# A change to a kernel

A Trainium2 kernel in Tile. Each change is traced through the code before it is run; then its result is given, and at the end why.

## The inputs

The reference program's inputs, by name, type and shape:

~~~text
x: float32 [1875, 256]
src: int32 [31875]
dst: int32 [31875]
edge_attr_32: float32 [31875, 32]
edge_type_8: int32 [31875]
edge_weight: float32 [31875]
L0_gnn_W1: float32 [4, 256, 256]
L0_gnn_b1: float32 [4, 256]
L0_gnn_W2: float32 [4, 256, 256]
L0_gnn_b2: float32 [4, 256]
L0_gnn_eW: float32 [4, 32, 256]
L0_gnn_eb: float32 [4, 256]
L0_gnn_eps: float32 [4]
L0_gnn_gamma: float32 [4, 256]
L0_gnn_beta: float32 [4, 256]
L0_ffn_attention_mask: float32 [8, 1, 1, 256]
L0_ffn_wr: float32 [256, 1]
L0_ffn_br: float32 [1]
L0_ffn_w1: float32 [256, 1024]
L0_ffn_b1: float32 [1024]
L0_ffn_w2: float32 [1024, 256]
L0_ffn_b2: float32 [256]
L1_gnn_W: float32 [8, 256, 256]
L1_gnn_attn_src: float32 [8, 32]
L1_gnn_attn_dst: float32 [8, 32]
L1_ffn_gate_w: float32 [256, 8]
L1_ffn_gate_b: float32 [8]
L1_ffn_w1: float32 [8, 256, 1024]
L1_ffn_b1: float32 [8, 1024]
L1_ffn_w2: float32 [8, 1024, 256]
L1_ffn_b2: float32 [8, 256]
L2_gnn_W1: float32 [256, 256]
L2_gnn_b1: float32 [256]
L2_gnn_W2: float32 [256, 256]
L2_gnn_b2: float32 [256]
L2_ffn_Wr: float32 [256, 8]
L2_ffn_br: float32 [8]
L2_ffn_ln_g: float32 [8, 256]
L2_ffn_ln_b: float32 [8, 256]
L2_ffn_W1: float32 [8, 256, 1024]
L2_ffn_b1: float32 [8, 1024]
L2_ffn_W2: float32 [8, 1024, 256]
L2_ffn_b2: float32 [8, 256]
L3_gnn_W: float32 [256, 256]
L3_gnn_b: float32 [256]
L3_ffn_gate_w: float32 [256, 16]
L3_ffn_gate_b: float32 [16]
L3_ffn_w1: float32 [16, 256, 512]
L3_ffn_b1: float32 [16, 512]
L3_ffn_w2: float32 [16, 512, 256]
L3_ffn_b2: float32 [16, 256]
L3_ffn_gamma: float32 [256]
L3_ffn_beta: float32 [256]
~~~

## The kernel

This version passes the check below. Parts that the changes do not touch are left out, as marked.

~~~python
from contextlib import ExitStack
import numpy as np
import concourse.bass as bass
import concourse.tile as tile
from concourse import mybir
from concourse._compat import with_exitstack
F32 = mybir.dt.float32
I32 = mybir.dt.int32
AF = mybir.ActivationFunctionType
ALU = mybir.AluOpType
AX = mybir.AxisListType
PSUM = bass.MemoryType.PSUM
DRAM = bass.MemoryType.DRAM
P = 128
N = 1875
NT = 15
NP = NT * P
E = 31875
ET = 250
EP = ET * P
D = 256
KD = D // P
ED = 32
NCHAIN = 3
TR = NP + P
CH = 3
NCH = NT // CH
CW = CH * P
EG = 10
R, H, HD = 8, 8, 32
CAP = 293
# ... lines 32 to 34 left out
WT = 18
WLAST = 12
WIN = [WT] * (NT - 1) + [WLAST]
WCOL = sum(WIN)
WG = 7
SL = 256
SH = SL // P
def most_tiles(e, k=2):
    return (k * N + e * (SL - 1)) // SL
def bcast(ap, n):
    return bass.AP(tensor=ap.tensor, offset=ap.offset, ap=[[0, P], [1, n]])
def by_tile(ap):
    return ap.rearrange("(t p) d -> p t d", p=P)
class Net:
    def __init__(self, ctx, tc, a, out):
# ... lines 50 to 55 stand in the diff
        self.x = const.tile([P, NT, D], F32, name="x")
        nc.sync.dma_start(self.x, by_tile(a["x"]))
        idx = {}
        for n in ("src", "dst", "edge_type_8"):
            idx[n] = const.tile([P, ET], I32, name=f"{n}_i")
            nc.scalar.dma_start(idx[n], a[n])
        self.wt = const.tile([P, ET], F32, name="wt")
        nc.scalar.dma_start(self.wt, a["edge_weight"])
        jp = const.tile([P, P], F32, name="jp")
        nc.gpsimd.iota(jp, pattern=[[1, P]], base=0, channel_multiplier=-1,
                       allow_small_or_imprecise_dtypes=True)
        self.ident = const.tile([P, P], F32, name="ident")
        nc.vector.tensor_scalar(self.ident, jp, 0.0, None, op0=ALU.is_equal)
        self.before = const.tile([P, P], F32, name="before")
        nc.vector.tensor_scalar(self.before, jp, 0.0, None, op0=ALU.is_lt)
# ... lines 71 to 74 left out
        self.zeros = const.tile([P, 272], F32, name="zeros")
# ... lines 76 to 79 left out
        self.pcol = const.tile([P, 1], F32, name="pcol")
        nc.gpsimd.iota(self.pcol, pattern=[[0, 1]], base=0, channel_multiplier=1,
                       allow_small_or_imprecise_dtypes=True)
        self.rank = const.tile([P, 16], F32, name="rank")
        nc.gpsimd.iota(self.rank, pattern=[[1, 16]], base=-100, channel_multiplier=0,
                       allow_small_or_imprecise_dtypes=True)
        self.steps = const.tile([P, 64], F32, name="steps")
        nc.gpsimd.iota(self.steps, pattern=[[1, 64]], base=0, channel_multiplier=0,
                       allow_small_or_imprecise_dtypes=True)
        self.token = const.tile([P, NT], F32, name="token")
        nc.gpsimd.iota(self.token, pattern=[[P, NT]], base=0, channel_multiplier=1,
                       allow_small_or_imprecise_dtypes=True)
        self.valid = const.tile([P, NT], F32, name="valid")
        nc.vector.tensor_scalar(self.valid, self.token, float(N), None, op0=ALU.is_lt)
# ... lines 94 to 105 left out
    def plan(self):
# ... lines 107 to 110 left out
        with tc.tile_pool(name="pl", bufs=1) as sb, tc.tile_pool(
            name="plp", bufs=2, space=PSUM
        ) as ps:
            cols = sb.tile([P, 5, ET], F32, name="cols")
# ... lines 115 to 119 left out
            rows = sb.tile([half, 2, 5, P], F32, name="rows")
# ... lines 121 to 155 left out
            nc.vector.tensor_scalar(self.starts[:, 0:NT - 1], st[:, 0:NT - 1], float(EP - P * WT),
                                    None, op0=ALU.min)
            nc.vector.tensor_scalar(self.starts[:, NT - 1:NT], st[:, NT - 1:NT],
                                    float(EP - P * WLAST), None, op0=ALU.min)
    def windows(self):
        nc, tc, a = self.nc, self.tc, self.a
        one = self.wpool
# ... lines 163 to 165 left out
        self.wtype = one.tile([P, WCOL], F32, name="w_type")
        self.wwt = one.tile([P, WCOL], F32, name="w_wt")
        self.wfirst = one.tile([P, WCOL], F32, name="w_first")
        self.wlast = one.tile([P, WCOL], F32, name="w_last")
# ... lines 170 to 176 stand in the diff
            first = sb.tile([P, NT, WT], F32, name="firstnode")
            nc.gpsimd.iota(first, pattern=[[P, NT], [0, WT]], base=0, channel_multiplier=0,
                           allow_small_or_imprecise_dtypes=True)
            first = first.rearrange("p t j -> p (t j)")
            groups = [list(range(g, min(g + WG, NT))) for g in range(0, NT, WG)]
            starts = []
            for t in range(NT):
                starts.append(nc.values_load(
                    self.starts[0:1, t:t + 1], engines=[mybir.EngineType.SP], min_val=0,
                    max_val=EP - P * WIN[t],
                    skip_runtime_bounds_check_because="counts of edges, held to the range"))
            for ts in groups:
                n = sum(WIN[t] for t in ts)
                c0 = ts[0] * WT
                w = sb.tile([n, 7, P], F32, name=f"rows{ts[0]}")
                for t in ts:
                    r = (t - ts[0]) * WT
                    nc.sync.dma_start(
                        w[r:r + WIN[t], 0:5, :],
                        self.lin[:, bass.ds(starts[t], P * WIN[t])].rearrange(
# ... lines 197 to 203 left out
                for i, out in enumerate((self.wsrc, self.wtsrc, self.wdst, self.wtype, self.wwt,
                                         self.wfirst, self.wlast)):
                    pt = ps.tile([P, n], F32, name="wcol")
                    nc.tensor.transpose(pt, w[:, i, :], self.ident[:n, :n])
                    if i == 2:
# ... lines 209 to 224 stand in the diff
            self.layer1_ffn()
            self.degrees()
            self.fast_layer2_gnn()
            self.layer2_ffn()
# ... lines 229 to 231 left out
    def slow(self):
        self.first_edges()
        self.prepare_experts()
# ... lines 235 to 243 left out
    def store(self):
        full = N // P
# ... lines 246 to 254 left out
    def norm_rows(self, out, x, sb):
# ... lines 256 to 264 left out
        nc.vector.tensor_scalar(out, x, mv[:, 0:1], rs, op0=ALU.subtract, op1=ALU.mult)
# ... lines 266 to 271 left out
    def fast_layer0_gnn(self):
        nc, tc, a = self.nc, self.tc, self.a
        with ExitStack() as ctx:
            one = ctx.enter_context(tc.tile_pool(name="q1", bufs=1))
            wp = ctx.enter_context(tc.tile_pool(name="qw", bufs=2))
            ys = [one.tile([P, NT, D], F32, name=f"y{i}") for i in range(2)]
            h = one.tile([P, NT, D], F32, name="hres")
            tables = [self.dram.tile([NP, D], F32, name=f"qt{l}") for l in range(4)]
            pools = {
                "g": ctx.enter_context(tc.tile_pool(name="qg", bufs=10)),
                "m": ctx.enter_context(tc.tile_pool(name="qm", bufs=4)),
                "s": ctx.enter_context(tc.tile_pool(name="qs", bufs=12)),
                "e": ctx.enter_context(tc.tile_pool(name="qe", bufs=2)),
                "pe": ctx.enter_context(tc.tile_pool(name="qp", bufs=1, space=PSUM)),
                "pa": ctx.enter_context(tc.tile_pool(name="qa", bufs=2, space=PSUM)),
                "mm": ctx.enter_context(tc.tile_pool(name="qx", bufs=2, space=PSUM)),
            }
            ebs = []
            for l in range(4):
                ebs.append(self.vector_row(one, a["L0_gnn_eb"][l], f"eb{l}"))
            with tc.tile_pool(name="qn", bufs=1) as sb:
                self.layernorm(ys[0], self.x, sb)
                t0 = sb.tile([P, NT, D], F32, name="tab0")
# ... lines 295 to 305 stand in the diff
            "w2": self.weight(wp, a["L0_gnn_W2"][l], "w2"),
            "b1": self.vector_col(wp, a["L0_gnn_b1"][l], D, "b1"),
            "b2": self.vector_row(wp, a["L0_gnn_b2"][l], "b2"),
            "eps": self.vector_row(wp, a["L0_gnn_eps"][l:l + 1], "eps", 1),
            "gam": self.vector_row(wp, a["L0_gnn_gamma"][nxt], "gam"),
            "bet": self.vector_row(wp, a["L0_gnn_beta"][nxt], "bet"),
        }
        nc.vector.tensor_scalar(w["eps"], w["eps"], 1.0, None, op0=ALU.add)
# ... lines 314 to 320 stand in the diff
                tiles = list(range(u, min(u + 8, WIN[t])))
                pes, gs = {}, {}
                for j in tiles:
                    i, v = j % 4, (j - u) // 4
                    if v == 0:
                        gs[i] = pools["g"].tile([P, 2, D], F32, name="g")
                        pes[i] = pools["pe"].tile([P, 2, D], F32, name=f"pe{i}")
                    self.gather(gs[i][:, v, :], tables[l], self.wsrc[:, t * WT + j:t * WT + j + 1])
                    nc.tensor.matmul(pes[i][:, v, :], self.attr[i * ED:(i + 1) * ED, t, j // 4, :],
                                     ew[i * ED:(i + 1) * ED, :], start=True, stop=True)
                for i in sorted(gs):
                    js = [j for j in tiles if j % 4 == i]
                    k = len(js)
                    m = pools["m"].tile([P, 2, width], F32, name="m")
# ... lines 335 to 344 stand in the diff
                                         stop=done == WIN[t] - 1)
                        done += 1
            self.fast_gine_node(l, t, acc, y, y_next, h, tables, ebs, w, pools)
    def fast_gine_node(self, l, t, acc, y, y_next, h, tables, ebs, w, pools):
        nc = self.nc
        sb, ps = pools["e"], pools["mm"]
        if l == 0:
            nc.vector.tensor_scalar(self.deg[:, t:t + 1], acc[:, D:D + 1], 1.0, None, op0=ALU.add)
        z = sb.tile([P, D], F32, name="z")
        nc.vector.scalar_tensor_tensor(z, y[:, t, :], w["eps"], acc[:, :D], op0=ALU.mult,
# ... lines 355 to 379 left out
        else:
            row = sb.tile([P, D], F32, name="row")
            nc.vector.tensor_tensor(row, o, ebs[l + 1], ALU.add)
            nc.sync.dma_start(tables[l + 1][t * P:(t + 1) * P, :], row)
    def fast_layer1_gnn(self):
        nc, tc, a = self.nc, self.tc, self.a
        width = D + H
        table = self.dram.tile([R * NP, width], F32, name="rq_h")
        with ExitStack() as ctx:
            keep = ctx.enter_context(tc.tile_pool(name="rq0", bufs=1))
            adst = keep.tile([P, NT, R, H], F32, name="adst")
            with ExitStack() as c2:
# ... lines 392 to 401 left out
                xl = one.tile([P, NT, D], F32, name="xl")
# ... lines 403 to 425 left out
            with ExitStack() as c2:
                one = c2.enter_context(tc.tile_pool(name="rq3", bufs=1))
                pools = {
# ... lines 429 to 433 left out
                    "pa": c2.enter_context(tc.tile_pool(name="rqa", bufs=2, space=PSUM)),
# ... lines 435 to 441 left out
    def fast_attention(self, t, table, adst, hot, pools):
        nc = self.nc
        width = D + H
        n = WIN[t]
        c0 = t * WT
        sb, ps = pools["b"], pools["pt"]
# ... lines 448 to 509 left out
        acc = pools["pa"].tile([P, width], F32, name="acc")
# ... lines 511 to 524 left out
    def fast_gcn(self, pre, x, w_ap, b_ap, out):
        nc, tc = self.nc, self.tc
        table = self.dram.tile([NP, D], F32, name=f"{pre}u")
        with ExitStack() as ctx:
# ... lines 529 to 544 left out
            for t in range(NT):
                acc = ps.tile([P, D], F32, name="acc")
# ... lines 547 to 559 left out
        with tc.tile_pool(name="q2", bufs=1) as one:
# ... lines 561 to 569 left out
    def fast_layer3_gnn(self):
        nc, tc, a = self.nc, self.tc, self.a
        with tc.tile_pool(name="q3", bufs=1) as one:
            xl = one.tile([P, NT, D], F32, name="xl")
# ... lines 574 to 580 left out
    def first_edges(self):
        nc = self.nc
        self.put = self.const.tile([P, ET], I32, name="put")
        with self.tc.tile_pool(name="fe", bufs=3) as sb, self.tc.tile_pool(
            name="fep", bufs=3, space=PSUM
        ) as ps, self.tc.tile_pool(name="fe1", bufs=1) as one:
# ... lines 587 to 593 left out
            later = one.tile([P, ET], F32, name="later")
            nc.vector.tensor_scalar(later, cnt, 0.5, None, op0=ALU.is_gt)
            own = one.tile([P, 1], F32, name="own")
            nc.vector.tensor_scalar(own, self.pcol, float(NP), None, op0=ALU.add)
            off = one.tile([P, ET], F32, name="off")
            nc.vector.tensor_scalar(off, self.dstf, own, -1.0, op0=ALU.subtract, op1=ALU.mult)
            nc.vector.tensor_tensor(off, off, later, ALU.mult)
            nc.vector.tensor_tensor(self.put, off, self.dstf, ALU.add)
    def dst_row(self, k, ps):
        t = ps.tile([P, P], F32, name="dst_row")
        self.nc.tensor.transpose(t, self.dstf[:, k:k + 1].to_broadcast([P, P]), self.ident)
        return t
    def gather(self, out, table, at):
        self.nc.gpsimd.indirect_dma_start(
            out=out, out_offset=None, in_=table,
# ... lines 609 to 617 stand in the diff
            t = self.dram.tile([TR, width], F32, name=f"{name}{c}")
            self.nc.sync.dma_start(
                by_tile(t), self.zeros[:, None, :width].to_broadcast([P, TR // P, width]))
            out.append(t)
# ... lines 622 to 634 left out
    def layernorm(self, out, x, sb):
        nc = self.nc
        st = sb.tile([P, NT, 6], F32, name="ln_st")
        mv = sb.tile([P, NT, 2], F32, name="ln_mv")
        for t in range(NT):
            nc.vector.bn_stats(st[:, t, :], x[:, t, :])
            nc.vector.bn_aggr(mv[:, t, :], st[:, t, :])
        ve = sb.tile([P, NT], F32, name="ln_ve")
        nc.vector.tensor_scalar(ve, mv[:, :, 1], LN_EPS, None, op0=ALU.add)
        rs = sb.tile([P, NT], F32, name="ln_rs")
        self.rsqrt(rs, ve, sb)
        for t in range(NT):
            nc.vector.tensor_scalar(out[:, t, :], x[:, t, :], mv[:, t, 0:1], rs[:, t:t + 1],
                                    op0=ALU.subtract, op1=ALU.mult)
    def affine(self, x, g, b):
# ... lines 650 to 652 left out
    def transposed(self, out, x, ps, rows=NP):
        nc = self.nc
        for r0 in range(0, rows, CW):
# ... lines 656 to 666 left out
    def vector_row(self, sb, ap, name, n=D):
        t = sb.tile([P, n], F32, name=name)
        self.nc.sync.dma_start(t, bcast(ap, n))
        return t
# ... lines 671 to 679 left out
    def added_up(self, out, tabs, sb, width, first=None):
# ... lines 681 to 688 left out
    def gine(self, l, y, out, skip):
        nc, tc, a = self.nc, self.tc, self.a
        width = D + 1 if l == 0 else D
        table = self.dram.tile([NP, D], F32, name=f"gy{l}")
        nc.sync.dma_start(by_tile(table), y)
        tabs = self.tables(f"gs{l}_", width)
        with ExitStack() as ctx:
            one = ctx.enter_context(tc.tile_pool(name=f"gi{l}", bufs=1))
            ea = ctx.enter_context(tc.tile_pool(name=f"gea{l}", bufs=2))
# ... lines 698 to 700 left out
            ew = one.tile([ED + 1, D], F32, name="ew")
            nc.sync.dma_start(ew[0:ED, :], a["L0_gnn_eW"][l])
            nc.sync.dma_start(ew[ED:ED + 1, :], a["L0_gnn_eb"][l:l + 1, :])
            for k in range(ET):
                if k % EG == 0:
                    at = ea.tile([ED + 1, EG * P], F32, name="at")
# ... lines 707 to 756 left out
    def spread(self, k, m, width, tabs, sb, ps, weighted=False):
# ... lines 758 to 772 left out
        with tc.tile_pool(name="l0", bufs=1) as one:
# ... lines 774 to 792 left out
        sb, ps, po = pools
        cols = slice(chunk * CW, (chunk + 1) * CW)
# ... lines 795 to 827 left out
    def first_max(self, hot, top, v, sb):
# ... lines 829 to 835 left out
        at = sb.tile([P, NT], F32, name="fm_at")
        nc.vector.tensor_reduce(at, hot, AX.X, ALU.min)
        nc.vector.tensor_tensor(hot, rank, at[:, :, None].to_broadcast(shape), ALU.is_equal)
    def top_two(self, v, sb, e):
        nc = self.nc
        hots, tops = [], []
# ... lines 842 to 860 left out
    def layer0_ffn(self):
        nc, tc, a = self.nc, self.tc, self.a
        keep = N // 2 - 1
        with ExitStack() as ctx:
            one = ctx.enter_context(tc.tile_pool(name="f0", bufs=1))
            xl = one.tile([P, NT, D], F32, name="xl")
# ... lines 867 to 876 left out
            ) as ps:
# ... lines 878 to 881 left out
                row = sb.tile([P, NP], F32, name="row")
# ... lines 883 to 888 left out
                own = sb.tile([P, NT], F32, name="own")
# ... lines 890 to 893 left out
                at = sb.tile([P, N], F32, name="at")
                nc.gpsimd.iota(at, pattern=[[1, N]], base=0, channel_multiplier=-1,
                               allow_small_or_imprecise_dtypes=True)
# ... lines 897 to 911 left out
                nc.vector.tensor_tensor(gate, above, own, ALU.mult)
            pools = (ctx.enter_context(tc.tile_pool(name="f0h", bufs=2)),
                     ctx.enter_context(tc.tile_pool(name="f0q", bufs=3, space=PSUM)),
                     ctx.enter_context(tc.tile_pool(name="f0r", bufs=3, space=PSUM)))
            def done(t, p):
                y = pools[0].tile([P, D], F32, name="y")
                nc.vector.tensor_tensor(y, b2, p, ALU.add)
                nc.vector.scalar_tensor_tensor(y, y, gate[:, t:t + 1], xl[:, t, :],
                                               op0=ALU.mult, op1=ALU.add)
                nc.vector.tensor_tensor(self.x[:, t, :], self.x[:, t, :], y, ALU.add)
            for c in range(NCH):
                self.ffn_block(pools, xT, w1, w2, b1, 4 * D // P, AF.Gelu_apprx_tanh, c, done)
    def layer1_ffn(self):
# ... lines 925 to 937 stand in the diff
            slot = one.tile([P, NT], I32, name="slot")
            with tc.tile_pool(name="f1a", bufs=1) as sb, tc.tile_pool(
                name="f1p", bufs=2, space=PSUM
            ) as ps:
                gw = self.weight(sb, a["L1_ffn_gate_w"], "gw")
                gb = self.vector_row(sb, a["L1_ffn_gate_b"], "gb", R)
                xl = sb.tile([P, NT, D], F32, name="xl")
                self.layernorm(xl, self.x, sb)
                xT = sb.tile([P, KD, NP], F32, name="xT")
                self.transposed(xT, xl, ps)
                lg = sb.tile([P, NT, R], F32, name="lg")
                self.logits(lg, xT, gw, gb, ps)
                pr = sb.tile([P, NT, R], F32, name="pr")
# ... lines 951 to 957 left out
                for t in range(NT):
# ... lines 959 to 961 left out
                    p = ps.tile([P, R], F32, name="ppos")
# ... lines 963 to 968 left out
                nc.vector.tensor_scalar(kept, nth, float(CAP), None, op0=ALU.is_le)
                nc.vector.tensor_tensor(gate, top, kept, ALU.mult)
                nc.vector.tensor_tensor(hot, hot, self.rank[:, None, :R].to_broadcast([P, NT, R]),
                                        ALU.mult)
                ex = sb.tile([P, NT], F32, name="ex")
                nc.vector.tensor_reduce(ex, hot, AX.X, ALU.add)
# ... lines 975 to 987 stand in the diff
            for e in range(R):
                w1 = self.weight(wp, a["L1_ffn_w1"][e], "w1")
                w2 = self.weight(wp, a["L1_ffn_w2"][e], "w2")
                b1 = self.vector_col(wp, a["L1_ffn_b1"][e], 4 * D, "b1")
                b2 = self.vector_row(wp, a["L1_ffn_b2"][e], "b2")
# ... lines 993 to 1000 stand in the diff
                for m in range(fc):
                    p1 = ps.tile([P, CAP], F32, name="hid")
                    for kc in range(KD):
                        nc.tensor.matmul(p1, w1[:, kc, m * P:(m + 1) * P], xeT[:, kc, :],
                                         start=kc == 0, stop=kc == KD - 1)
                    nc.scalar.activation(hT[:, m, :], p1, AF.Relu, bias=b1[:, m:m + 1])
                for i in range(CH):
                    n = min(P, CAP - i * P)
# ... lines 1009 to 1015 left out
            for t in range(NT):
                y = sb.tile([P, D], F32, name="y", bufs=4)
                self.gather(y, ybuf, slot[:, t:t + 1])
# ... lines 1019 to 1021 left out
    def finite(self, y, sb):
# ... lines 1023 to 1026 left out
        nc.vector.memset(z, 0.0)
        nc.vector.copy_predicated(z, number, y)
        for op, limit, v in ((ALU.is_gt, FMAX, self.big[:, 0, :]), (ALU.is_lt, -FMAX, self.big[:, 1, :])):
            over = sb.tile([P, D], I32, name="over")
# ... lines 1031 to 1062 stand in the diff
        tiles = most_tiles(en)
        shape = [P, NT, en]
        both = sb.tile(shape, F32, name="both")
        nc.vector.tensor_tensor(both, hots[0], hots[1], ALU.add)
        nc.vector.tensor_tensor(both, both, self.valid[:, :, None].to_broadcast(shape), ALU.mult)
# ... lines 1068 to 1072 left out
        seen = sb.tile([P, NT + 1, en], F32, name="seen")
# ... lines 1074 to 1078 left out
        full = sb.tile([P, en, most], F32, name="full")
# ... lines 1080 to 1087 left out
        for e in range(en):
            nc.vector.tensor_tensor(ends[:, e + 1:e + 2], ends[:, e:e + 1], fill[:, e:e + 1], ALU.add)
        base = sb.tile([P, en], F32, name="base")
        nc.vector.tensor_scalar(base, ends[:, 0:en], float(SL), None, op0=ALU.mult)
        past = sb.tile([1, tiles, en], F32, name="past")
        nc.vector.tensor_tensor(past, self.steps[0:1, :tiles, None].to_broadcast([1, tiles, en]),
                                ends[0:1, None, 1:].to_broadcast([1, tiles, en]), ALU.subtract)
        nc.vector.tensor_scalar(past, past, 0.0, None, op0=ALU.is_ge)
        who = sb.tile([1, tiles], F32, name="who")
        nc.vector.tensor_reduce(who, past, AX.X, ALU.add)
        expert = sb.tile([1, tiles], I32, name="expert")
        nc.vector.tensor_scalar(expert, who, float(en - 1), None, op0=ALU.min)
# ... lines 1100 to 1109 stand in the diff
            nc.vector.tensor_reduce(sl, pick, AX.X, ALU.add)
            nc.vector.tensor_scalar(sl, sl, own, None, op0=ALU.subtract)
            nc.vector.tensor_tensor(sl, sl, self.valid, ALU.mult)
            slot = sb.tile([P, NT], I32, name=f"slot{i}")
            nc.vector.tensor_scalar(slot, sl, own, None, op0=ALU.add)
            out.append(slot)
# ... lines 1116 to 1131 stand in the diff
            pt = ctx.enter_context(tc.tile_pool(name=f"{pre}t", bufs=1, space=PSUM))
            ps = ctx.enter_context(tc.tile_pool(name=f"{pre}q", bufs=3, space=PSUM))
            po = ctx.enter_context(tc.tile_pool(name=f"{pre}r", bufs=3, space=PSUM))
            for k in range(most_tiles(en)):
                e = nc.values_load(expert[0:1, k:k + 1], engines=[mybir.EngineType.SP], min_val=0,
# ... lines 1137 to 1143 stand in the diff
                nc.sync.dma_start(v, small.rearrange("(e p) w -> e p w", p=P)[bass.ds(e, 1)]
                                  .rearrange("o p w -> p (o w)"))
                w2 = wp.tile([P, fc, D], F32, name="w2")
                nc.sync.dma_start(w2, a[w2n][bass.ds(e, 1)].rearrange("o (c p) m -> p (o c) m", p=P))
                token = sb.tile([P, SH], I32, name="token")
                nc.vector.tensor_copy(token, x[:, :, D + 1])
                xT = sb.tile([P, KD, SL], F32, name="xeT")
                p = pt.tile([P, KD, SL], F32, name="xpose")
                for c in range(KD):
                    for i in range(SH):
                        nc.tensor.transpose(p[:, c, i * P:(i + 1) * P], x[:, i, c * P:(c + 1) * P],
                                            self.ident)
                    if affine:
# ... lines 1157 to 1159 left out
                if not affine:
                    nc.vector.tensor_copy(xT, p)
                hT = sb.tile([P, fc, SL], F32, name="hidT")
                for m in range(fc):
                    p1 = ps.tile([P, SL], F32, name="hid")
# ... lines 1165 to 1168 left out
                for i in range(SH):
                    p2 = po.tile([P, D], F32, name="out")
                    for m in range(fc):
                        nc.tensor.matmul(p2, hT[:, m, i * P:(i + 1) * P], w2[:, m, :],
# ... lines 1173 to 1185 stand in the diff
        nc.sync.dma_start(b2, self.a[b2n])
        for t in range(NT):
            pt = ps.tile([en, P], F32, name="gTp")
            nc.tensor.transpose(pt, gate[:, t, :], self.ident)
            gT = sb.tile([en, P], F32, name="gT", bufs=2)
            nc.scalar.copy(gT, pt)
            pb = ps.tile([P, D], F32, name="gb2")
# ... lines 1193 to 1203 stand in the diff
            one = ctx.enter_context(tc.tile_pool(name="f2", bufs=1))
            rows = one.tile([P, NT, 2, D + 2], F32, name="rows")
            ex = ExitStack()
            with ex:
# ... lines 1208 to 1211 left out
                gb = self.vector_row(sb, a["L2_ffn_br"], "gb", R)
                xl = sb.tile([P, NT, D], F32, name="xl")
                self.layernorm(xl, self.x, sb)
                xT = sb.tile([P, KD, NP], F32, name="xT")
                self.transposed(xT, xl, px)
                lo = sb.tile([P, NT, R], F32, name="lo")
                self.logits(lo, xT, gw, gb, px)
                pr = sb.tile([P, NT, R], F32, name="pr")
                self.softmax(pr, lo, sb, R)
                hots, tops = self.top_two(pr, sb, R)
                sm = sb.tile([P, NT], F32, name="sm")
                nc.vector.tensor_tensor(sm, tops[0], tops[1], ALU.add)
                nc.vector.reciprocal(sm, sm)
                for t in tops:
                    nc.vector.tensor_tensor(t, t, sm, ALU.mult)
# ... lines 1227 to 1237 stand in the diff
        en = 16
        with ExitStack() as ctx:
            one = ctx.enter_context(tc.tile_pool(name="f3", bufs=1))
            y = one.tile([P, NT, D], F32, name="y")
            rows = one.tile([P, NT, 2, D + 2], F32, name="rows")
            ex = ExitStack()
            with ex:
# ... lines 1245 to 1248 left out
                gb = self.vector_row(sb, a["L3_ffn_gate_b"], "gb", en)
                self.layernorm(y, self.x, sb)
                xT = sb.tile([P, KD, NP], F32, name="xT")
                self.transposed(xT, y, px)
                lo = sb.tile([P, NT, en], F32, name="lo")
                self.logits(lo, xT, gw, gb, px)
                hots, tops = self.top_two(lo, sb, en)
                ex_ = sb.tile([P, NT], F32, name="ex")
                nc.vector.tensor_tensor(ex_, tops[1], tops[0], ALU.subtract)
                nc.scalar.activation(ex_, ex_, AF.Exp)
                w0 = sb.tile([P, NT], F32, name="w0")
                nc.vector.tensor_scalar(w0, ex_, 1.0, None, op0=ALU.add)
                nc.vector.reciprocal(w0, w0)
                nc.vector.tensor_tensor(ex_, ex_, w0, ALU.mult)
# ... lines 1263 to 1273 stand in the diff
                self.layernorm(z, y, sb)
                self.affine(z, self.vector_row(sb, a["L3_ffn_gamma"], "gam"),
                            self.vector_row(sb, a["L3_ffn_beta"], "bet"))
                nc.vector.tensor_tensor(self.x, self.x, z, ALU.add)
    def layer1_gnn(self):
        nc, tc, a = self.nc, self.tc, self.a
        width = D + H
        ha = self.dram.tile([R * NP, D], F32, name="rg_h")
        at = self.dram.tile([R * NP, 2 * H], F32, name="rg_a")
        am = self.dram.tile([NP, H], F32, name="rg_m")
        maxs = self.tables("rg_mx", H)
        sums = self.tables("rg_s", width)
        with ExitStack() as ctx:
# ... lines 1287 to 1296 left out
            xl = one.tile([P, NT, D], F32, name="xl")
# ... lines 1298 to 1379 left out
        row = ps.tile([P, H, P], F32, name="srow")
# ... lines 1381 to 1394 left out
        with self.tc.tile_pool(name="dg", bufs=1) as sb:
# ... lines 1396 to 1407 left out
        tabs = self.tables(f"{pre}s", D)
# ... lines 1409 to 1440 left out
        with tc.tile_pool(name="g2", bufs=1) as one:
# ... lines 1442 to 1452 left out
        with tc.tile_pool(name="g3", bufs=1) as one:
            xl = one.tile([P, NT, D], F32, name="xl")
# ... lines 1455 to 1502 left out
~~~

## The check

Each version is built for the chip and then run in the instruction-level simulator with its race detector on. The run must end, and the outputs must be finite and agree with the reference within bounds. A version can fail by a data race, a semaphore race, a deadlock, NaN or inf, wrong values, a read of memory that it has not written, or a refusal by the build. The simulator fills memory that was never written with NaN and refuses most reads of bytes that still belong to an earlier tile. Tile gives a tile its slot at its first write; tiles of one tag take their slots in the order in which the code first writes them, while other ready work may be reordered; a deadlock over slots is found when the kernel is built.

## Change 1, to the kernel above

~~~diff
--- before.py
+++ after.py
@@ -50,6 +50,7 @@
         self.tc, self.nc, self.a, self.out = tc, tc.nc, a, out
         self.const = ctx.enter_context(tc.tile_pool(name="const", bufs=1))
         self.dram = ctx.enter_context(tc.tile_pool(name="dram", bufs=1, space=DRAM))
+        self.groups = []
         self.constants()
     def constants(self):
         nc, const, a = self.nc, self.const, self.a
@@ -170,7 +171,6 @@
         self.iota = one.tile([P, P], F32, name="iota")
         nc.gpsimd.iota(self.iota, pattern=[[1, P]], base=0, channel_multiplier=0,
                        allow_small_or_imprecise_dtypes=True)
-        self.attr = one.tile([P, NT, -(-WT // 4), P], F32, name="w_attr")
         with tc.tile_pool(name="wn", bufs=1) as sb, tc.tile_pool(
             name="wnp", bufs=3, space=PSUM
         ) as ps:
@@ -209,16 +209,18 @@
                         nc.vector.tensor_tensor(out[:, cs], pt, first[:, cs], ALU.subtract)
                     else:
                         nc.vector.tensor_copy(out[:, cs], pt)
-            for t in range(NT):
-                v = a["edge_attr_32"][:, bass.ds(starts[t], P * WIN[t])].rearrange(
-                    "d (j p) -> d j p", p=P)
-                for i in range(4):
-                    k = -(-(WIN[t] - i) // 4)
-                    nc.sync.dma_start(self.attr[i * ED:(i + 1) * ED, t, 0:k, :], v[:, i:WIN[t]:4, :])
+        return starts
+    def window_attrs(self, one, starts):
+        nc = self.nc
+        self.attr = one.tile([P, NT, -(-WT // 4), P], F32, name="w_attr")
+        for t in range(NT):
+            v = self.a["edge_attr_32"][:, bass.ds(starts[t], P * WIN[t])].rearrange(
+                "d (j p) -> d j p", p=P)
+            for i in range(4):
+                k = -(-(WIN[t] - i) // 4)
+                nc.sync.dma_start(self.attr[i * ED:(i + 1) * ED, t, 0:k, :], v[:, i:WIN[t]:4, :])
     def fast(self):
         with self.tc.tile_pool(name="win", bufs=1) as self.wpool:
-            self.windows()
-            self.prepare_experts()
             self.fast_layer0_gnn()
             self.layer0_ffn()
             self.fast_layer1_gnn()
@@ -295,11 +297,15 @@
                 nc.vector.tensor_tensor(t0, ys[0], ebs[0][:, None, :].to_broadcast([P, NT, D]),
                                         ALU.add)
                 nc.sync.dma_start(by_tile(tables[0]), t0)
+            starts = self.windows()
+            w = self.gine_weights(0, wp)
+            self.window_attrs(one, starts)
             for l in range(4):
-                self.fast_gine(l, ys[l % 2], ys[(l + 1) % 2], h, tables, ebs, wp, pools)
-    def fast_gine(self, l, y, y_next, h, tables, ebs, wp, pools):
-        nc, tc, a = self.nc, self.tc, self.a
-        width = D + 1 if l == 0 else D
+                self.fast_gine(l, ys[l % 2], ys[(l + 1) % 2], h, tables, ebs, w, pools)
+                if l < 3:
+                    w = self.gine_weights(l + 1, wp)
+    def gine_weights(self, l, wp):
+        nc, a = self.nc, self.a
         nxt = (l + 1) % 4
         w = {
             "w1": self.weight(wp, a["L0_gnn_W1"][l], "w1"),
@@ -314,7 +320,15 @@
         ew = wp.tile([P, D], F32, name="ew")
         for i in range(4):
             nc.sync.dma_start(ew[i * ED:(i + 1) * ED, :], a["L0_gnn_eW"][l])
+        w["ew"] = ew
+        return w
+    def fast_gine(self, l, y, y_next, h, tables, ebs, w, pools):
+        nc = self.nc
+        width = D + 1 if l == 0 else D
+        ew = w["ew"]
         for t in range(NT):
+            if l == 1 and t == 3:
+                self.prepare_experts()
             acc = pools["pa"].tile([P, width], F32, name="acc")
             done = 0
             for u in range(0, WIN[t], 8):
@@ -335,10 +349,11 @@
                     nc.vector.tensor_tensor(gs[i][:, :k, :], gs[i][:, :k, :], pes[i][:, :k, :],
                                             ALU.add)
                     nc.scalar.activation(m[:, :k, :D], gs[i][:, :k, :], AF.Relu)
+                    if l == 0:
+                        c = t * WT + js[0]
+                        nc.vector.tensor_copy(m[:, :k, D:], self.wwt[:, c:c + 4 * k - 3:4, None])
                     for v, j in enumerate(js):
                         c = t * WT + j
-                        if l == 0:
-                            nc.gpsimd.tensor_copy(m[:, v, D:], self.wwt[:, c:c + 1])
                         s = pools["s"].tile([P, P], F32, name="s")
                         self.member(s, c)
                         nc.tensor.matmul(acc, s, m[:, v, :], start=done == 0,
@@ -609,9 +624,27 @@
             in_offset=bass.IndirectOffsetOnAxis(ap=at, axis=0))
     def scatter(self, table, at, in_, add):
         kw = {"compute_op": ALU.add} if add else {}
-        self.nc.gpsimd.indirect_dma_start(
+        return self.nc.gpsimd.indirect_dma_start(
             out=table, out_offset=bass.IndirectOffsetOnAxis(ap=at, axis=0),
             in_=in_, in_offset=None, **kw)
+    def group(self):
+        self.groups.append([])
+        return len(self.groups) - 1
+    def apart(self, g, ins):
+        self.tc.declare_no_dep(ins.ins, group=f"apart{g}",
+                               reason="each row is written once in the group")
+        self.tc.add_to_no_dep_group(f"apart{g}", ins.ins)
+        self.groups[g].append(ins)
+    def complete(self, g):
+        f = self.nc.gpsimd.memset(self.const.tile([1, 1], F32, name=f"done{g}"), 0.0)
+        for i in self.groups[g]:
+            self.behind(f, i)
+        return f
+    def behind(self, ins, first):
+        self.tc.add_manual_dep(
+            ins.ins, first.ins.name,
+            mybir.DependencyInfo(mybir.DependencyClass.Sync, mybir.DependencyReason.DATA),
+            reason="reads rows that the other wrote")
     def tables(self, name, width):
         out = []
         for c in range(NCHAIN):
@@ -925,13 +958,8 @@
         nc, tc, a = self.nc, self.tc, self.a
         fc = 4 * D // P
         slots = R * CAP
-        rows = -(-(slots + P) // P) * P
-        buf = self.dram.tile([rows, D], F32, name="slots_in")
-        ybuf = self.dram.tile([rows, D], F32, name="slots_out")
-        nc.sync.dma_start(by_tile(buf), self.zeros[:, None, :D].to_broadcast([P, rows // P, D]))
-        for r0 in range(slots, rows, P):
-            n = min(P, rows - r0)
-            nc.sync.dma_start(ybuf[r0:r0 + n, :], self.zeros[:n, :D])
+        buf, ybuf = self.room1
+        into = self.group()
         with ExitStack() as ctx:
             one = ctx.enter_context(tc.tile_pool(name="f1", bufs=1))
             gate = one.tile([P, NT], F32, name="gate")
@@ -975,13 +1003,14 @@
                 sl = sb.tile([P, NT], F32, name="sl")
                 nc.vector.tensor_scalar(ex, ex, 100.0, float(CAP), op0=ALU.add, op1=ALU.mult)
                 nc.vector.scalar_tensor_tensor(sl, nth, -1.0, ex, op0=ALU.add, op1=ALU.add)
-                own = sb.tile([P, 1], F32, name="own")
-                nc.vector.tensor_scalar(own, self.pcol, float(slots), None, op0=ALU.add)
-                nc.vector.tensor_scalar(sl, sl, own, None, op0=ALU.subtract)
+                own = sb.tile([P, NT], F32, name="own")
+                nc.vector.tensor_scalar(own, self.token, float(slots), None, op0=ALU.add)
+                nc.vector.tensor_tensor(sl, sl, own, ALU.subtract)
                 nc.vector.tensor_tensor(sl, sl, kept, ALU.mult)
-                nc.vector.tensor_scalar(slot, sl, own, None, op0=ALU.add)
+                nc.vector.tensor_tensor(slot, sl, own, ALU.add)
                 for t in range(NT):
-                    self.scatter(buf, slot[:, t:t + 1], xl[:, t, :], False)
+                    self.apart(into, self.scatter(buf, slot[:, t:t + 1], xl[:, t, :], False))
+                filled = self.complete(into)
             wp = ctx.enter_context(tc.tile_pool(name="f1w", bufs=2))
             sb = ctx.enter_context(tc.tile_pool(name="f1h", bufs=2))
             ps = ctx.enter_context(tc.tile_pool(name="f1q", bufs=2, space=PSUM))
@@ -993,8 +1022,10 @@
                 xe = sb.tile([P, CH, D], F32, name="xe")
                 full = CAP // P
                 r0 = e * CAP
-                nc.sync.dma_start(xe[:, :full, :], by_tile(buf[r0:r0 + full * P, :]))
-                nc.sync.dma_start(xe[:CAP - full * P, full, :], buf[r0 + full * P:r0 + CAP, :])
+                self.behind(nc.sync.dma_start(xe[:, :full, :], by_tile(buf[r0:r0 + full * P, :])),
+                            filled)
+                self.behind(nc.sync.dma_start(xe[:CAP - full * P, full, :],
+                                              buf[r0 + full * P:r0 + CAP, :]), filled)
                 xeT = sb.tile([P, KD, CAP], F32, name="xeT")
                 self.transposed(xeT, xe, ps, CAP)
                 hT = sb.tile([P, fc, CAP], F32, name="hidT")
@@ -1031,32 +1062,42 @@
             nc.vector.tensor_scalar(over, z, limit, None, op0=op)
             nc.vector.copy_predicated(z, over, v)
         nc.vector.tensor_copy(y, z)
-    def slot_rows(self, name, en):
-        nc = self.nc
-        n = most_tiles(en) * SH + 1
-        blank = self.const.tile([P, D + 2], F32, name="blank")
-        nc.vector.memset(blank, 0.0)
-        nc.vector.tensor_scalar(blank[:, D + 1:], self.pcol, float(NP), None, op0=ALU.add)
-        slots = self.dram.tile([n * P, D + 2], F32, name=f"{name}_slots")
-        nc.sync.dma_start(by_tile(slots), blank[:, None, :].to_broadcast([P, n, D + 2]))
-        tabs = []
-        for i in range(SH):
-            t = self.dram.tile([TR, D], F32, name=f"{name}_sums{i}")
-            nc.sync.dma_start(by_tile(t), self.zeros[:, None, :D].to_broadcast([P, TR // P, D]))
-            tabs.append(t)
-        return slots, tabs
-    def small_columns(self, name, en, vectors):
+    def later(self, ins):
+        self.tc.keep_in_program_order(ins)
+    def slot_rows1(self):
+        nc = self.nc
+        slots = R * CAP
+        n = -(-(slots + NP) // P)
+        buf = self.dram.tile([n * P, D], F32, name="slots_in")
+        ybuf = self.dram.tile([n * P, D], F32, name="slots_out")
+        self.later(nc.sync.dma_start(by_tile(buf), self.zeros[:, None, :D].to_broadcast([P, n, D])))
+        self.later(nc.sync.dma_start(by_tile(ybuf[slots:slots + NP, :]),
+                                     self.zeros[:, None, :D].to_broadcast([P, NT, D])))
+        return buf, ybuf
+    def slot_rows(self, name, en, sb):
+        nc = self.nc
+        n = most_tiles(en) * SH
+        own = sb.tile([P, n, 2], F32, name="own")
+        nc.gpsimd.iota(own, pattern=[[P, n], [0, 2]], base=2 * NP, channel_multiplier=1,
+                       allow_small_or_imprecise_dtypes=True)
+        nc.vector.memset(own[:, :, 0:1], 0.0)
+        slots = self.dram.tile([n * P + 2 * P, D + 2], F32, name=f"{name}_slots")
+        to = by_tile(slots[0:n * P, :])
+        self.later(nc.sync.dma_start(to[:, :, 0:D], self.zeros[:, None, :D].to_broadcast([P, n, D])))
+        self.later(nc.sync.dma_start(to[:, :, D:], own))
+        return slots, self.dram.tile([2 * NP + n * P, D], F32, name=f"{name}_outs")
+    def small_columns(self, name, en, vectors, sb):
         nc, a = self.nc, self.a
         w = sum(n // P for _, n in vectors)
         out = self.dram.tile([en * P, w], F32, name=f"{name}_cols")
-        with self.tc.tile_pool(name=f"{name}cl", bufs=1) as sb:
-            t = sb.tile([P, en, w], F32, name="cols")
-            c = 0
-            for v, n in vectors:
-                for e in range(en):
-                    nc.sync.dma_start(t[:, e, c:c + n // P], a[v][e].rearrange("(c p) -> p c", p=P))
-                c += n // P
-            nc.sync.dma_start(by_tile(out), t)
+        t = sb.tile([P, en, w], F32, name="cols")
+        c = 0
+        for v, n in vectors:
+            for e in range(en):
+                self.later(nc.sync.dma_start(t[:, e, c:c + n // P],
+                                             a[v][e].rearrange("(c p) -> p c", p=P)))
+            c += n // P
+        nc.sync.dma_start(by_tile(out), t)
         return out
     def assign(self, hots, en, sb, ps):
         nc = self.nc
@@ -1100,10 +1141,10 @@
         at = sb.tile(shape, F32, name="at")
         nc.vector.tensor_tensor(at, seen[:, 0:NT, :], within, ALU.add)
         nc.vector.tensor_tensor(at, at, base[:, None, :].to_broadcast(shape), ALU.add)
-        own = sb.tile([P, 1], F32, name="own")
-        nc.vector.tensor_scalar(own, self.pcol, float(tiles * SL), None, op0=ALU.add)
         out = []
         for i in range(2):
+            own = sb.tile([P, 1], F32, name="own")
+            nc.vector.tensor_scalar(own, self.pcol, float(tiles * SL + i * P), None, op0=ALU.add)
             pick = sb.tile(shape, F32, name="pick")
             nc.vector.tensor_tensor(pick, at, hots[i], ALU.mult)
             sl = sb.tile([P, NT], F32, name="sl")
@@ -1116,16 +1157,21 @@
         return out, expert
     def dispatch(self, slots, at, ws, rows):
         nc = self.nc
+        g = self.group()
         for i in range(2):
             nc.vector.tensor_copy(rows[:, :, i, D:D + 1], ws[i][:, :, None])
-            nc.vector.tensor_copy(rows[:, :, i, D + 1:], self.token[:, :, None])
+            nc.vector.tensor_scalar(rows[:, :, i, D + 1:], self.token[:, :, None], float(i * NP), None,
+                                    op0=ALU.add)
         for t in range(NT):
             for i in range(2):
-                self.scatter(slots, at[i][:, t:t + 1], rows[:, t, i, :], False)
-    def few_experts(self, pre, act, en, f, expert, slots, tabs, small, acc, w1n, w2n, affine):
+                self.apart(g, self.scatter(slots, at[i][:, t:t + 1], rows[:, t, i, :], False))
+        return self.complete(g)
+    def few_experts(self, pre, act, en, f, expert, filled, slots, outs, small, acc, w1n, w2n,
+                    affine):
         nc, tc, a = self.nc, self.tc, self.a
         fc = f // P
         w = fc + (2 * KD if affine else 0)
+        g = self.group()
         with ExitStack() as ctx:
             wp = ctx.enter_context(tc.tile_pool(name=f"{pre}w", bufs=2))
             sb = ctx.enter_context(tc.tile_pool(name=f"{pre}h", bufs=2))
@@ -1137,7 +1183,7 @@
                                    max_val=en - 1,
                                    skip_runtime_bounds_check_because="held to the last expert")
                 x = sb.tile([P, SH, D + 2], F32, name="xe")
-                nc.sync.dma_start(x, by_tile(slots[k * SL:(k + 1) * SL, :]))
+                self.behind(nc.sync.dma_start(x, by_tile(slots[k * SL:(k + 1) * SL, :])), filled)
                 w1 = wp.tile([P, KD, f], F32, name="w1")
                 nc.sync.dma_start(w1, a[w1n][bass.ds(e, 1)].rearrange("o (c p) m -> p (o c) m", p=P))
                 v = wp.tile([P, w], F32, name="cols")
@@ -1173,13 +1219,16 @@
                                          start=m == 0, stop=m == fc - 1)
                     y = sb.tile([P, D], F32, name="ye", bufs=4)
                     nc.vector.tensor_scalar(y, p2, x[:, i, D:D + 1], None, op0=ALU.mult)
-                    self.scatter(tabs[i], token[:, i:i + 1], y, True)
+                    self.apart(g, self.scatter(outs, token[:, i:i + 1], y, False))
+            done = self.complete(g)
             with tc.tile_pool(name=f"{pre}s", bufs=2) as sb:
                 for t in range(NT):
-                    for i in range(SH):
-                        s = sb.tile([P, D], F32, name=f"sum{i}", bufs=4)
-                        nc.sync.dma_start(s, tabs[i][t * P:(t + 1) * P, :])
-                        nc.vector.tensor_tensor(acc[:, t, :], acc[:, t, :], s, ALU.add)
+                    n = min(P, N - t * P)
+                    s = sb.tile([P, 2, D], F32, name="sum", bufs=6)
+                    v = outs[0:2 * NP, :].rearrange("(i n) d -> n i d", i=2)
+                    self.behind(nc.sync.dma_start(s[:n], v[t * P:t * P + n]), done)
+                    for i in range(2):
+                        nc.vector.tensor_tensor(acc[:n, t, :], acc[:n, t, :], s[:n, i, :], ALU.add)
     def gated_biases(self, acc, gate, en, b2n, sb, ps):
         nc = self.nc
         b2 = sb.tile([en, D], F32, name="b2")
@@ -1193,11 +1242,13 @@
             nc.tensor.matmul(pb, gT, b2, start=True, stop=True)
             nc.vector.tensor_tensor(acc[:, t, :], acc[:, t, :], pb, ALU.add)
     def prepare_experts(self):
-        self.room2 = self.slot_rows("f2", R)
-        self.room3 = self.slot_rows("f3", 16)
-        self.small2 = self.small_columns("f2", R, [("L2_ffn_b1", 4 * D), ("L2_ffn_ln_g", D),
-                                                   ("L2_ffn_ln_b", D)])
-        self.small3 = self.small_columns("f3", 16, [("L3_ffn_b1", 2 * D)])
+        self.room1 = self.slot_rows1()
+        with self.tc.tile_pool(name="pe", bufs=1) as sb:
+            self.room2 = self.slot_rows("f2", R, sb)
+            self.room3 = self.slot_rows("f3", 16, sb)
+            self.small2 = self.small_columns("f2", R, [("L2_ffn_b1", 4 * D), ("L2_ffn_ln_g", D),
+                                                       ("L2_ffn_ln_b", D)], sb)
+            self.small3 = self.small_columns("f3", 16, [("L3_ffn_b1", 2 * D)], sb)
     def layer2_ffn(self):
         nc, tc, a = self.nc, self.tc, self.a
         with ExitStack() as ctx:
@@ -1227,11 +1278,11 @@
                 at, expert = self.assign(hots, R, one, ps)
                 self.layernorm(rows[:, :, 0, 0:D], xl, sb)
                 nc.scalar.copy(rows[:, :, 1, 0:D], rows[:, :, 0, 0:D])
-                self.dispatch(self.room2[0], at, tops, rows)
+                filled = self.dispatch(self.room2[0], at, tops, rows)
                 gate = sb.tile([P, NT, R], F32, name="gate")
                 self.gates(gate, hots, tops, sb, R)
                 self.gated_biases(self.x, gate, R, "L2_ffn_b2", sb, ps)
-            self.few_experts("e2", AF.Gelu, R, 4 * D, expert, *self.room2, self.small2, self.x,
+            self.few_experts("e2", AF.Gelu, R, 4 * D, expert, filled, *self.room2, self.small2, self.x,
                              "L2_ffn_W1", "L2_ffn_W2", True)
     def layer3_ffn(self):
         nc, tc, a = self.nc, self.tc, self.a
@@ -1263,11 +1314,11 @@
                 at, expert = self.assign(hots, en, one, ps)
                 for i in range(2):
                     nc.scalar.copy(rows[:, :, i, 0:D], y)
-                self.dispatch(self.room3[0], at, [w0, ex_], rows)
+                filled = self.dispatch(self.room3[0], at, [w0, ex_], rows)
                 gate = sb.tile([P, NT, en], F32, name="gate")
                 self.gates(gate, hots, [w0, ex_], sb, en)
                 self.gated_biases(y, gate, en, "L3_ffn_b2", sb, ps)
-            self.few_experts("e3", AF.Relu, en, 2 * D, expert, *self.room3, self.small3, y,
+            self.few_experts("e3", AF.Relu, en, 2 * D, expert, filled, *self.room3, self.small3, y,
                              "L3_ffn_w1", "L3_ffn_w2", False)
             with tc.tile_pool(name="f3b", bufs=1) as sb:
                 z = sb.tile([P, NT, D], F32, name="z")
~~~

### Trace

1. Inventory, in diff order.
- `self.groups = []`, set before `constants()`.
- `windows()`: `w_attr` leaves the `win` pool; `windows` returns `starts`; `window_attrs` allocates `w_attr` in `q1`.
- `fast()`: `windows` and `prepare_experts` leave its head.
- `fast_layer0_gnn`: `windows`, `gine_weights(0)` and `window_attrs` run after the `qn` block; weights for l+1 follow layer l.
- `fast_gine`: `prepare_experts` at l=1, t=3; the weight column is one VectorE copy instead of GpSimd copies.
- `scatter` returns its instruction; `group`, `apart`, `complete`, `behind` are new.
- `layer1_ffn`: `room1`, per-token spare rows, grouped scatters.
- `slot_rows1`, `slot_rows`, `small_columns`: new fills, pool `pe`.
- `assign`, `dispatch`, `few_experts`: distinct rows, plain scatters into `outs`, then a read of two rows per token.

2. Moved names. `wsrc` and `wwt` are first read in `fast_gine`, after `starts = self.windows()`. `self.attr` is written by `window_attrs(one, starts)` before the l loop. `room1`, `room2`, `room3`, `small2` and `small3` are set at l=1, t=3, before `layer1_ffn` on the fast path. `slow` still calls `prepare_experts`. The t0 block before `windows` reads only `ys[0]` and `ebs`. Every read follows its writer.

3. Space of the move. `w_attr` is 15·5·128·4 = 38400 bytes in either pool. The `wn` rows, printed as `w = sb.tile([n, 7, P]...)` for three groups, take 3·3584 bytes, and `first` 1080. They now live beside `q1`, but `w_attr` is allocated only after `wn` closes. SBUF growth is not a concern.

4. PSUM. Does `wnp` fit inside the open layer-0 pools? `pe0`..`pe3` are [P,2,256] F32, 2048 bytes each: 4 banks. `acc` is 1028 bytes, two slots: 2 banks. `qx` with bufs=2 needs at least 2 banks. That is 8. `wcol` with bufs=3 needs 3 more, 11 if every open pool owned its banks throughout. However, no tile of `qp`, `qa` or `qx` is made before `windows` returns, and `wnp` is closed by then. A tile receives its slot at its first write, and the old `blank` tile was added to the open `const` pool inside `win`, so an open pool is not a fixed reservation. The `wcol` transposes need rows of `lin`, not any `pe` tile, so they can drain and give the banks back. This fits under allocation at first write; the printed lines do not exclude a build refusal under a fixed reservation.

5. Weight pool. `qw` has bufs=2. `gine_weights(0)` fills one slot per tag, layer 0 uses it, and `gine_weights(1)` takes the other. `gine_weights(2)` reuses the first after layer 0's readers. At most two are live; no slot cycle.

6. Weight column. `self.wwt[:, c:c + 4 * k - 3:4, None]`: t=0, u=0, i=0 has js 0,4, k=2, slice 0:5:4, two elements. At u=16, j=16, k=1, one element. At t=14, u=8, j=11: c=263, slice 263:264, inside WCOL=14·18+12=264. The target `m[:, :k, D:]` is [P,k,1] when l=0. VectorE accepts both SBUF operands. The matmul reads the whole `m` row after both writers.

7. Group ordering. Is a fill before a scatter still ordered? Only scatters enter `apart{g}`; the fill does not. Readers: `complete` issues a GpSimd memset with a Sync dependency on every scatter, and each read is `behind` it. The Trainium skill's DMA page says the same queue does not order DMAs and the full completion semaphore does; the Sync edges are such waits, not queue order. In layer 1 both `xe` reads carry `filled`; in `few_experts` the x read carries `filled` and the sum read `done`. No reader is missing.

8. Uniqueness, layer 1. Unordered scatters are safe only if rows differ. `own` is `token + 2344`, rows 2344..4263. `n = -(-(2344 + 1920)//128)` = 34, 4352 rows, so in bounds. Kept tokens take expert·293+nth−1. An unkept token gets its own row. The gather of `ybuf` reads at most 4263, and `ybuf[slots:slots + NP, :]` is zeroed for exactly 2344..4263; rows below come from the experts' unseen stores, whose code is unchanged.

9. Uniqueness, dispatch. For R=8, `most_tiles` = (3750+2040)//256 = 22, so n=44 and n·P=5632=tiles·SL. Padding tokens go to 5632+i·128+p; only t=14, p≥83 is invalid, so each p occurs once per i, up to 5887, inside 5632+256. For en=16: 7830//256=30, n=60, 7680, the same form. Valid tokens have distinct ranks in `seen`+`within`+`base`. Unique.

10. Uniqueness, `outs`. Blank slots hold `2NP + 128·j + p` = 3840+r by the iota pattern `[[P, n], [0, 2]]`; column 0 is then zeroed as weight. Filled slots hold `token + i*NP`, below 3840. `outs` has 3840+n·P rows, so the largest, 3840+5631=9471, fits 9472. Each (token, i) occupies one slot; k runs over 22 tiles, i over 2 halves. All are distinct, so plain writes replace the accumulation.

11. Unwritten reads. `outs` is never zero-filled. Reads cover t·128..+n with n=83 at t=14, hence tokens 0..1874 and 1920..3794, all valid and written by both choices. `s[:n]` and `acc[:n]` leave unwritten partitions alone. `x` reads rows 0..5631, filled in columns 0:D by zeros and D: by `own`. The two spare blocks are never read.

12. Tags. `own` and `cols` in `pe` recur with bufs=1; the second first write waits for the first's DMA, which precedes it in the code. `own` inside `assign`'s loop likewise waits for i=0's `slot`. The `done{g}` tiles have distinct names. No wait points forward. `keep_in_program_order` keeps that same direction; its internals and those of `declare_no_dep` are not visible.

13. Register lifetime: `starts` is used once more after `gine_weights`, on SP as before; fifteen values, no new engine.

14. Weighing. No race, unwritten row or slot cycle follows from the lines. The riskiest new access is the unfilled `outs` read under unordered scatters, closed by `n = min(P, N - t * P)` and `self.behind(..., done)`. The remaining doubt is `wnp` beside eight banks' worth of pools, where the refusal would come first if it came. A pass is the expected result.

Verdict before the run: it passes the check (chance of passing: 66 in 100).

### Result

The version was refused by the build.

~~~text
ValueError: Not enough space for pool "wnp" with 6 kb per partition, max_allocated=0 in MemoryType.PSUM. There was 0 banks left
  Pool allocated at kernel.py:174
  line 1551, in kernel: net_kernel(tc, args, out)
~~~

## Trying a fix

The build found 0 PSUM banks for pool "wnp". Its 6 kb per partition is three `wcol` slots of one 2 kb bank. Step 4 counts 11 banks but wrongly excuses them: an open pool holds its banks, although a tile gets its slot only at its first write. `qp` holds four banks, `qa` two and, as its bufs=2 suggests, `qx` likely two, which is all 8. The added `starts = self.windows()` opens `wnp` while `ctx` keeps them open; before, `windows` ran and closed `wnp` first. A repair must open those three pools after `windows` returns. Their first use is in `fast_gine`, so this keeps the move of `windows` and every buffer count. The printed `prepare_experts` opens no PSUM pool.

~~~diff
--- before.py
+++ after.py
@@ -285,7 +285,4 @@
                 "s": ctx.enter_context(tc.tile_pool(name="qs", bufs=12)),
                 "e": ctx.enter_context(tc.tile_pool(name="qe", bufs=2)),
-                "pe": ctx.enter_context(tc.tile_pool(name="qp", bufs=1, space=PSUM)),
-                "pa": ctx.enter_context(tc.tile_pool(name="qa", bufs=2, space=PSUM)),
-                "mm": ctx.enter_context(tc.tile_pool(name="qx", bufs=2, space=PSUM)),
             }
             ebs = []
@@ -299,4 +296,7 @@
                 nc.sync.dma_start(by_tile(tables[0]), t0)
             starts = self.windows()
+            pools["pe"] = ctx.enter_context(tc.tile_pool(name="qp", bufs=1, space=PSUM))
+            pools["pa"] = ctx.enter_context(tc.tile_pool(name="qa", bufs=2, space=PSUM))
+            pools["mm"] = ctx.enter_context(tc.tile_pool(name="qx", bufs=2, space=PSUM))
             w = self.gine_weights(0, wp)
             self.window_attrs(one, starts)
~~~

`wnp` now needs three banks while none of the layer-0 PSUM pools is open, and the later three need the eight banks after it closes. The `qn` work and `gine_weights` take no PSUM pool in their printed calls. SBUF pools keep their order; `wn`, about 12 kb in printed tiles, sits beside `q1` but after `qn` closes. The refusal may have hidden a fault in the grouped scatters or in SBUF space, so some doubt stays. Chance of passing: 77 in 100.

The patched version passed the check.

The pass confirms that the three PSUM pools held the banks that `wnp` lacked, and that nothing else in the change fails this check; it was not run on a chip. The patch cures the fault for the check and keeps the move of `windows`. The layer-0 PSUM pools now take banks that `wnp` held, so their first writes there wait for the last uses of the `wcol` tiles. The try's "must open those three pools" is too strict: `wnp` needs three banks, and opening `qp` alone after `windows` would have left it four. The try's two banks for `qx` rested on left-out tiles.

## Why change 1 failed

The message decides the rule: a pool needs its whole space beside that of every pool still open around it. The PSUM skill page gives 8 banks of 2 KiB per partition, and the three pools entered on `ctx` stay open for the whole of `fast_layer0_gnn`.

In the earlier kernel `self.windows()` ran in `fast()` before `fast_layer0_gnn`, and its `with` closed `wnp` before those pools existed.

On a chip. The build refuses this version, so no program exists and nothing reaches a chip.

The trace in hindsight. Step 4 went wrong. It reached the right sum, "11 if every open pool owned its banks throughout", then dismissed it: "no tile of `qp`, `qa` or `qx` is made before `windows` returns". That took the rule that a tile gets its slot at first write and applied it to the pool's own space, which is a different thing. Its support, that `blank` was added to the open `const` pool, shows only that an open pool may gain tiles; it does not show that an open pool holds no banks.

The order was readable before a run: the `pools` dictionary stands above `starts = self.windows()`. Step 14 kept the doubt but still made a pass the expected result.

Step 3 closed the SBUF question on `w_attr` and the `wn` tiles and did not count the other `q` pools open beside `wn`. Its argument that "`w_attr` is allocated only after `wn` closes" leans on the same timing as step 4, although `q1` is open while `wn` is. The patched version passed, so SBUF space did suffice, but not for that reason.

To carry over. When a call that opens its own pool is moved into a scope where other pools of the same memory are open, add up the space of every open pool, in PSUM its banks, including pools whose tiles come only later. First-write timing of a tile's slot does not free its pool's space.
